# A change to a kernel

A Trainium2 kernel in raw Bass. Each change is traced through the code before it is run; then its result is given, and at the end why.

## The inputs

From the reference program:

~~~python
kernel_name = 'mk_dlrm_tower_d1_rec_r8_9929d6'
~~~

The reference program's inputs, by name, type and shape:

~~~text
dense_ctx: float32 [1024, 16]
ids: int32 [1024, 32]
tbl_0: float32 [12500, 32]
tbl_1: float32 [1250, 32]
tbl_2: float32 [125000, 32]
tbl_3: float32 [12500, 32]
tbl_4: float32 [12500, 32]
tbl_5: float32 [12500, 32]
tbl_6: float32 [1000, 32]
tbl_7: float32 [125000, 32]
tbl_8: float32 [125000, 32]
tbl_9: float32 [12500, 32]
tbl_10: float32 [1000, 32]
tbl_11: float32 [1000, 32]
tbl_12: float32 [1000, 32]
tbl_13: float32 [1000, 32]
tbl_14: float32 [1000, 32]
tbl_15: float32 [1250, 32]
tbl_16: float32 [125000, 32]
tbl_17: float32 [1250, 32]
tbl_18: float32 [1000, 32]
tbl_19: float32 [125000, 32]
tbl_20: float32 [125000, 32]
tbl_21: float32 [125000, 32]
tbl_22: float32 [1000, 32]
tbl_23: float32 [1250, 32]
tbl_24: float32 [1250, 32]
tbl_25: float32 [12500, 32]
tbl_26: float32 [1250, 32]
tbl_27: float32 [1250, 32]
tbl_28: float32 [1000, 32]
tbl_29: float32 [1000, 32]
tbl_30: float32 [1000, 32]
tbl_31: float32 [1250, 32]
W_top1: float32 [145, 512]
b_top1: float32 [512]
W_top2: float32 [512, 256]
b_top2: float32 [256]
W_top3: float32 [256, 1]
L0_rec_W0: float32 [128, 1024]
L0_rec_b0: float32 [128]
L0_rec_W1: float32 [128, 2048]
L0_rec_b1: float32 [128]
L0_rec_W2: float32 [1, 2048]
L0_rec_b2: float32 [1]
~~~

## The kernel

This version passes the check below.

~~~python
from contextlib import ExitStack
import concourse.bass as bass
from concourse import mybir
F32 = mybir.dt.float32
F32R = mybir.dt.float32r
I32 = mybir.dt.int32
ALU = mybir.AluOpType
ACT = mybir.ActivationFunctionType
AX_X = mybir.AxisListType.X
P = 128
BANK = 512
BATCH, FIELDS, DIM = 1024, 32, 32
HID = 64
CHUNK = 1024
ROWS = CHUNK // DIM
CHUNKS = BATCH * DIM // CHUNK
QUADS = P // FIELDS
PART = CHUNK // QUADS
GATHERS = PART // DIM
ROLLS = 4
H_ROLL = 16
UNROLL = 4
PAIR = 2
PAIRS0 = ROLLS // PAIR
PAIRS1 = ROLLS
RING = 3
SPLIT_RING = 2
DENSE = 16
TOP1, TOP2 = 512, 256
M1, M2 = TOP1 // P, TOP2 // P
BATCH_HALVES = BATCH // BANK
def x_shift(quad, b):
    return ROLLS * quad + b
def first0(c):
    return (c - 1) * (PAIRS0 + PAIRS1) + PAIRS0 if not isinstance(c, int) or c > 0 else 0
def first1(c):
    return c * (PAIRS0 + PAIRS1) + PAIRS0 + (0 if is_last(c) else PAIRS0)
def slot0(c):
    return first0(c) % RING if isinstance(c, int) else first0(1) % RING
def slot1(c):
    return first1(c) % RING if isinstance(c, int) else first1(1) % RING
def is_last(c):
    return isinstance(c, int) and c == CHUNKS - 1
def is_first(c):
    return isinstance(c, int) and c == 0
def not_first(c, n=1):
    return not isinstance(c, int) or c >= n
def y_partition(j):
    return FIELDS * j
assert (PAIRS0 + PAIRS1) % RING == 0 and PAIRS1 % SPLIT_RING == 0
def build_tower(nc, gather_ids, row_base, table, w0, w0_swapped, w1_whole, w1_split, w2, b0, b1, b2,
                dense_t, wt1a, wt1b, bt1, wt2, bt2, wt3, out):
    with ExitStack() as ctx:
        def sb(name, shape, dt=F32):
            return ctx.enter_context(nc.sbuf_tensor(name, shape, dt))
        def psum(name, cols):
            return ctx.enter_context(nc.psum_tensor(name, [P, cols], F32))
        def sem(name):
            return ctx.enter_context(nc.semaphore(name))
        eye_dram = nc.dram_tensor("eye_dram", [QUADS * FIELDS], F32).ap()
        x_dram = nc.dram_tensor("x_dram", [CHUNKS, 2, FIELDS, CHUNK], F32).ap()
        w0_sb = sb("w0_sb", [P, ROLLS, P])
        w16_sb = sb("w16_sb", [P, QUADS, P], F32R)
        w1_sb = sb("w1_sb", [P, PAIRS1 * PAIR, P])
        w1_hi = sb("w1_hi", [P, PAIRS1 * PAIR, P], F32R)
        w1_lo = sb("w1_lo", [P, PAIRS1 * PAIR, P], F32R)
        w2_sb = sb("w2_sb", [P, 2, P])
        b0_sb = sb("b0_sb", [P, 1])
        b1_sb = sb("b1_sb", [P, 1])
        b2_sb = sb("b2_sb", [P, 1])
        eye_row = sb("eye_row", [1, QUADS * FIELDS])
        quad_ones = sb("quad_ones", [P, FIELDS])
        wt1a_sb = sb("wt1a_sb", [P, TOP1])
        wt1b_sb = sb("wt1b_sb", [P, TOP1])
        wt2_sb = sb("wt2_sb", [P, M1, TOP2])
        wt3_sb = sb("wt3_sb", [P, M2])
        bt1_sb = sb("bt1_sb", [P, M1])
        bt2_sb = sb("bt2_sb", [P, M2])
        ids_sb = sb("ids_sb", [P, CHUNKS * GATHERS], I32)
        base_sb = sb("base_sb", [P, UNROLL * GATHERS], I32)
        rows_sb = sb("rows_sb", [P, UNROLL * GATHERS], I32)
        table_warm = sb("table_warm", [P, 1])
        gathered = sb("gathered", [P, UNROLL, PART])
        x_part16 = sb("x_part16", [P, 2, PART])
        x_base = sb("x_base", [P, 2, CHUNK])
        x_roll = sb("x_roll", [P, 2, ROLLS, CHUNK])
        h_roll = sb("h_roll", [P, 2, ROLLS, CHUNK])
        raw16 = sb("raw16", [P, PART])
        hi16 = sb("hi16", [P, PART], F32R)
        lo16 = sb("lo16", [P, PART], F32R)
        prod = sb("prod", [P, RING, PAIR, CHUNK])
        raw = sb("raw", [P, PAIR, CHUNK])
        prod_hi = sb("prod_hi", [P, SPLIT_RING, PAIR, CHUNK], F32R)
        prod_lo = sb("prod_lo", [P, SPLIT_RING, PAIR, CHUNK], F32R)
        direct = sb("direct", [P, 2, CHUNK])
        h2 = sb("h2", [P, 2, BANK])
        h2x = sb("h2x", [P, UNROLL, PART])
        z2_sb = sb("z2_sb", [P, PART])
        z2_sum = sb("z2_sum", [P, CHUNKS // UNROLL * (PART // DIM)])
        top_a = sb("top_a", [P, BATCH])
        top_b = sb("top_b", [P, BATCH])
        early = h_roll[:, 1, 0:3, :].rearrange("p a (t n) -> p (a t) n", n=P)
        w0_swap, w16_raw, w16_swap, w16_rest = [early[:, 4 * k:4 * (k + 1), :] for k in range(4)]
        w1_raw = early[:, 16:24, :]
        mlp1 = h_roll[:, 0, :, :]
        mlp1_hi = prod_hi[:, :, :, :].rearrange("p s k n -> p (s k) n")
        mlp1_lo = prod_lo[:, :, :, :].rearrange("p s k n -> p (s k) n")
        wt2_hi = w1_hi[:, :, :].rearrange("p t n -> p (t n)").rearrange("p (k n) -> p k n", n=TOP2)
        wt2_lo = w1_lo[:, :, :].rearrange("p t n -> p (t n)").rearrange("p (k n) -> p k n", n=TOP2)
        mlp2 = x_roll[:, 0, 0:M2, :]
        y_sb = direct[:, 0, 0:BANK]
        z0_ps = psum("z0_ps", CHUNK)
        z1_ps = psum("z1_ps", CHUNK)
        u_ps = psum("u_ps", PART)
        z2_ps = psum("z2_ps", PART)
        mlp_ps = psum("mlp_ps", 2 * BANK)
        mlp_banks = [t[:, k * BANK:(k + 1) * BANK] for t in (z0_ps, mlp_ps, z1_ps) for k in range(2)]
        ids_loaded = sem("ids_loaded")
        rows_made = sem("rows_made")
        gather_done = [sem(f"gather_done{u}") for u in range(UNROLL)]
        x_stored = [sem(f"x_stored{s}") for s in range(2)]
        x_base_loaded = [sem(f"x_base_loaded{s}") for s in range(2)]
        x_part16_loaded = [sem(f"x_part16_loaded{s}") for s in range(2)]
        x_roll_loaded = [[sem(f"x_roll_loaded{s}_{b}") for b in range(ROLLS)] for s in range(2)]
        w0_loaded = sem("w0_loaded")
        w1_loaded = sem("w1_loaded")
        biases_loaded = sem("biases_loaded")
        mlp_loaded = sem("mlp_loaded")
        w16_loaded = sem("w16_loaded")
        w0_ready = sem("w0_ready")
        w16_summed = sem("w16_summed")
        w16_hi_ready = sem("w16_hi_ready")
        w16_rest_ready = sem("w16_rest_ready")
        w16_rest_placed = sem("w16_rest_placed")
        w16_ready = sem("w16_ready")
        w1_hi_ready = sem("w1_hi_ready")
        w1_ready = sem("w1_ready")
        eye_zeroed = sem("eye_zeroed")
        eye_made = sem("eye_made")
        eye_stored = sem("eye_stored")
        ones_ready = sem("ones_ready")
        top_b_zeroed = sem("top_b_zeroed")
        raw16_ready = sem("raw16_ready")
        hi16_ready = sem("hi16_ready")
        lo16_ready = sem("lo16_ready")
        pairs16_used = sem("pairs16_used")
        first_tile_ready = sem("first_tile_ready")
        prod_ready = sem("prod_ready")
        prod_used = sem("prod_used")
        raw_ready = sem("raw_ready")
        hi_ready = sem("hi_ready")
        lo_ready = sem("lo_ready")
        split_used = sem("split_used")
        u_done = sem("u_done")
        z2_done = sem("z2_done")
        h1_ready = sem("h1_ready")
        h1_rolled = [[sem(f"h1_rolled{s}_{a}") for a in range(1, ROLLS)] for s in range(2)]
        direct0_ready = sem("direct0_ready")
        direct1_ready = sem("direct1_ready")
        h2_ready = sem("h2_ready")
        h2x_ready = sem("h2x_ready")
        direct_summed = sem("direct_summed")
        z2_relu = sem("z2_relu")
        z2_summed = sem("z2_summed")
        z2_row = [sem(f"z2_row{j}") for j in range(BATCH_HALVES)]
        mlp_done = sem("mlp_done")
        mlp_relu = sem("mlp_relu")
        mlp1_rounded = sem("mlp1_rounded")
        mlp1_split = sem("mlp1_split")
        wt2_hi_ready = sem("wt2_hi_ready")
        wt2_ready = sem("wt2_ready")
        y_ready = [sem(f"y_ready{j}") for j in range(BATCH_HALVES)]
        y_stored = sem("y_stored")
        def wait(eng, s, value):
            if not isinstance(value, int) or value > 0:
                eng.wait_ge(s, value)
        def settled(eng, value):
            return value if isinstance(value, int) else eng.snap(eng.to_reg(value))
        def over_chunks(eng, step):
            groups = CHUNKS // UNROLL
            for u in range(UNROLL):
                step(u, u, 0)
            with eng.Fori(1, groups - 1) as group:
                for u in range(UNROLL):
                    step(group * UNROLL + u, u, group)
            for u in range(UNROLL):
                step((groups - 1) * UNROLL + u, u, groups - 1)
        def row_of_z2(eng, j, u):
            groups = CHUNKS // UNROLL // BATCH_HALVES
            rows = PART // DIM
            sums = slice(j * groups * rows, (j + 1) * groups * rows)
            row = top_b[0:1, u * BATCH // UNROLL:(u + 1) * BATCH // UNROLL].rearrange("p (q g) -> p q g", q=QUADS)
            eng.dma_start(row[:, :, sums], z2_sum[FIELDS * u:FIELDS * u + QUADS, sums]).then_inc(z2_row[j], 16)
        def half_batch(top, j):
            cols = BATCH // (UNROLL * QUADS) // BATCH_HALVES
            return top.rearrange("p (a g) -> p a g", a=UNROLL * QUADS)[:, :, j * cols:(j + 1) * cols]
        block = ctx.enter_context(nc.Block())
        @block.gpsimd
        def _(pool):
            nc.gpsimd.memset(eye_row[:, :], 0.0).then_inc(eye_zeroed, 1)
            pool.wait_ge(eye_zeroed, 1)
            nc.gpsimd.memset(eye_row[:, 0:(QUADS - 1) * (FIELDS + 1) + 1:FIELDS + 1], 1.0).then_inc(eye_made, 1)
            pool.wait_ge(ids_loaded, 32)
            def gather_group(group):
                cols = UNROLL * GATHERS
                made = settled(pool, group + 1)
                freed = [0 if isinstance(group, int) else settled(pool, (group - 1) * UNROLL + u + 1)
                         for u in range(UNROLL)]
                for u in range(UNROLL):
                    wait(pool, gather_done[u], 16 * GATHERS * group)
                nc.gpsimd.tensor_tensor(rows_sb[:, :], ids_sb[:, bass.ds(group * cols, cols)], base_sb[:, :],
                                        ALU.add).then_inc(rows_made, 1)
                pool.wait_ge(ids_loaded, 32)
                pool.wait_ge(rows_made, made)
                for u in range(UNROLL):
                    pool.wait_ge(ids_loaded, 32)
                    wait(pool, h2x_ready, freed[u])
                    for g in range(GATHERS):
                        col = u * GATHERS + g
                        nc.gpsimd.indirect_dma_start(
                            gathered[:, u, g * DIM:(g + 1) * DIM], None, table,
                            bass.IndirectOffsetOnAxis(ap=rows_sb[:, col:col + 1], axis=0),
                        ).then_inc(gather_done[u], 16)
            gather_group(0)
            with pool.Fori(1, CHUNKS // UNROLL) as group:
                gather_group(group)
        @block.sync
        def _(sp):
            def store_x(c, u, group):
                at = c * (2 * FIELDS * CHUNK)
                sp.wait_ge(gather_done[u], (group + 1) * (16 * GATHERS))
                for copy in range(2):
                    to = bass.AP(x_dram.tensor, at + copy * (FIELDS * CHUNK),
                                 [[CHUNK, FIELDS], [PART, QUADS], [1, PART]])
                    sp.dma_start(to, gathered[:, u, :]).then_inc(x_stored[u % 2], 16)
            def load_x(c, u):
                s = u % 2
                at = c * (2 * FIELDS * CHUNK)
                reuses = not_first(c, 2)
                stored = settled(sp, 16 * (c - s + 2))
                if reuses:
                    before = settled(sp, c - 1)
                    products0_before = settled(sp, first0(c - 2) + PAIRS0)
                    products1_before = [settled(sp, first1(c - 2) + b + 1) for b in range(ROLLS)]
                sp.wait_ge(x_stored[s], stored)
                if reuses:
                    sp.wait_ge(prod_ready, products0_before)
                sp.dma_start(x_base[:, s, :], bass.AP(x_dram.tensor, at, [[CHUNK, FIELDS], [0, QUADS], [1, CHUNK]])
                             ).then_inc(x_base_loaded[s], 16)
                for b in range(ROLLS):
                    if reuses:
                        sp.wait_ge(prod_ready, products1_before[b])
                        if b == 0 and is_first(c - 2):
                            sp.wait_ge(raw_ready, 1)
                    src = bass.AP(x_dram.tensor, at + x_shift(0, b) * CHUNK,
                                  [[CHUNK, FIELDS], [x_shift(1, 0) * CHUNK, QUADS], [1, CHUNK]])
                    sp.dma_start(x_roll[:, s, b, :], src).then_inc(x_roll_loaded[s][b], 16)
                if reuses:
                    sp.wait_ge(raw16_ready, before)
                sp.dma_start(x_part16[:, s, :], bass.AP(x_dram.tensor, at + FIELDS // 2 * CHUNK,
                                                        [[CHUNK, FIELDS], [PART, QUADS], [1, PART]])
                             ).then_inc(x_part16_loaded[s], 16)
            def step(c, u, group):
                store_x(c, u, group)
                load_x(c, u)
            sp.dma_start(ids_sb[:, :], gather_ids).then_inc(ids_loaded, 16)
            sp.wait_ge(eye_made, 1)
            sp.dma_start(eye_dram.rearrange("(o n) -> o n", o=1), eye_row[:, :]).then_inc(eye_stored, 16)
            sp.wait_ge(eye_stored, 16)
            sp.dma_start(quad_ones[:, :], bass.AP(eye_dram.tensor, 0, [[0, FIELDS], [FIELDS, QUADS], [1, FIELDS]])
                         ).then_inc(ones_ready, 16)
            over_chunks(sp, step)
            sp.wait_ge(top_b_zeroed, 1)
            for j in range(BATCH_HALVES):
                sp.wait_ge(z2_summed, CHUNKS // UNROLL // BATCH_HALVES * (j + 1))
                for u in range(UNROLL):
                    if j < BATCH_HALVES - 1 or u % 2 == 1:
                        row_of_z2(sp, j, u)
        @block.vector
        def _(dve):
            nc.vector.memset(top_b[:, :], 0.0).then_inc(top_b_zeroed, 1)
            dve.wait_ge(w0_loaded, 32)
            nc.vector.tensor_tensor(w0_sb[:, :, :], w0_sb[:, :, :], w0_swap, ALU.add).then_inc(w0_ready, 1)
            dve.wait_ge(w16_loaded, 32)
            nc.vector.tensor_tensor(w16_raw, w16_raw, w16_swap, ALU.add).then_inc(w16_summed, 1)
            dve.wait_ge(w16_summed, 1)
            nc.vector.tensor_copy(w16_sb[:, :, :], w16_raw).then_inc(w16_hi_ready, 1)
            dve.wait_ge(w16_hi_ready, 1)
            nc.vector.tensor_tensor(w16_rest, w16_raw, w16_sb[:, :, :], ALU.subtract).then_inc(w16_rest_ready, 1)
            def twice(ap):
                return ap.unsqueeze(1).to_broadcast([P, PAIR, CHUNK])
            def whole(n, slot, in0, in1):
                wait(dve, prod_used, n - RING + 1)
                nc.vector.tensor_tensor(prod[:, slot % RING, :, :], in0, in1, ALU.mult).then_inc(prod_ready, 1)
            def products0(c, u, group):
                s = u % 2
                dve.wait_ge(x_base_loaded[s], (c - s + 2) * 8)
                if is_first(c):
                    dve.wait_ge(x_roll_loaded[s][0], 16)
                    nc.vector.tensor_tensor(prod[:, 0, 0, :], x_base[:, s, :], x_roll[:, s, 0, :], ALU.mult
                                            ).then_inc(first_tile_ready, 1)
                    dve.wait_ge(x_roll_loaded[s][1], 16)
                    nc.vector.tensor_tensor(prod[:, 0, 1, :], x_base[:, s, :], x_roll[:, s, 1, :], ALU.mult
                                            ).then_inc(prod_ready, 1)
                for k in range(1 if is_first(c) else 0, PAIRS0):
                    for b in range(k * PAIR, (k + 1) * PAIR):
                        dve.wait_ge(x_roll_loaded[s][b], (c - s + 2) * 8)
                    whole(first0(c) + k, slot0(c) + k, twice(x_base[:, s, :]), x_roll[:, s, k * PAIR:(k + 1) * PAIR, :])
                dve.wait_ge(gather_done[u], (group + 1) * (16 * GATHERS))
                dve.wait_ge(x_part16_loaded[s], (c - s + 2) * 8)
                wait(dve, lo16_ready, c)
                nc.vector.tensor_tensor(raw16[:, :], gathered[:, u, :], x_part16[:, s, :], ALU.mult
                                        ).then_inc(raw16_ready, 1)
            def split_rest16(c):
                dve.wait_ge(hi16_ready, c + 1)
                wait(dve, pairs16_used, c)
                nc.vector.tensor_tensor(lo16[:, :], raw16[:, :], hi16[:, :], ALU.subtract).then_inc(lo16_ready, 1)
            def split_product(c, u, b):
                s = u % 2
                if b == 0:
                    for a in range(PAIR, ROLLS):
                        dve.wait_ge(h1_rolled[s][a - 1], (c - s + 2) * 16)
                wait(dve, lo_ready, c * PAIRS1 + b)
                nc.vector.tensor_tensor(raw[:, :, :], h_roll[:, s, PAIR:2 * PAIR, :], twice(x_roll[:, s, b, :]),
                                        ALU.mult).then_inc(raw_ready, 1)
            def split_rest(c, b):
                dve.wait_ge(hi_ready, c * PAIRS1 + b + 1)
                slot = b % SPLIT_RING
                nc.vector.tensor_tensor(prod_lo[:, slot, :, :], raw[:, :, :], prod_hi[:, slot, :, :], ALU.subtract
                                        ).then_inc(lo_ready, 1)
            def layer2(c, u, group):
                dve.wait_ge(u_done, c + 1)
                wait(dve, z2_done, group)
                nc.vector.tensor_tensor(h2x[:, u, :], u_ps[:, :], gathered[:, u, :], ALU.mult).then_inc(h2x_ready, 1)
            def sum_direct(c, u, group):
                dve.wait_ge(direct0_ready, c + 1)
                dve.wait_ge(direct1_ready, c + 1)
                rows = PART // DIM
                sums = top_a[:, u * BATCH // UNROLL:(u + 1) * BATCH // UNROLL].rearrange("p (q g) -> p q g", q=QUADS)
                nc.vector.tensor_reduce(sums[:, :, bass.ds(group * rows, rows)],
                                        direct[:, u % 2, :].rearrange("p (q r d) -> p q r d", q=QUADS, d=DIM),
                                        AX_X, ALU.add).then_inc(direct_summed, 1)
            def sum_z2(group):
                dve.wait_ge(z2_relu, group + 1)
                cols = PART // DIM
                nc.vector.tensor_reduce(z2_sum[:, bass.ds(group * cols, cols)],
                                        z2_sb[:, :].rearrange("p (r d) -> p r d", d=DIM),
                                        AX_X, ALU.add).then_inc(z2_summed, 1)
            def step(c, u, group):
                s = u % 2
                if not is_last(c):
                    products0(c + 1, (u + 1) % UNROLL, group if u < UNROLL - 1 else group + 1)
                dve.wait_ge(h1_ready, 2 * (c + 1))
                dve.wait_ge(h1_rolled[s][0], (c - s + 2) * 16)
                for b in range(ROLLS):
                    split_last = b == 0 and is_first(c)
                    if not split_last:
                        split_product(c, u, b)
                    if b == 0 and not is_last(c):
                        split_rest16(c + 1)
                    whole(first1(c) + b, slot1(c) + b, h_roll[:, s, 0:PAIR, :], twice(x_roll[:, s, b, :]))
                    if split_last:
                        split_product(c, u, b)
                    if b == 1 and not_first(c):
                        sum_direct(c - 1, (u - 1) % UNROLL, group if u else group - 1)
                    split_rest(c, b)
                    if b == 1 and not_first(c):
                        layer2(c - 1, (u - 1) % UNROLL, group if u else group - 1)
                    if b == 3 and u == 1 and not_first(c, UNROLL):
                        sum_z2(group - 1)
            dve.wait_ge(w16_rest_placed, 16)
            nc.vector.tensor_copy(w16_sb[:, :, :], w16_raw).then_inc(w16_ready, 1)
            products0(0, 0, 0)
            split_rest16(0)
            dve.wait_ge(w1_loaded, 48)
            nc.vector.tensor_copy(w1_hi[:, :, :], w1_raw).then_inc(w1_hi_ready, 1)
            dve.wait_ge(w1_hi_ready, 1)
            nc.vector.tensor_tensor(w1_lo[:, :, :], w1_raw, w1_hi[:, :, :], ALU.subtract).then_inc(w1_ready, 1)
            over_chunks(dve, step)
            layer2(CHUNKS - 1, UNROLL - 1, CHUNKS // UNROLL - 1)
            sum_direct(CHUNKS - 1, UNROLL - 1, CHUNKS // UNROLL - 1)
            sum_z2(CHUNKS // UNROLL - 1)
            dve.wait_ge(mlp_loaded, 16 * 7)
            dve.wait_ge(split_used, CHUNKS * PAIRS1)
            nc.vector.tensor_copy(wt2_hi, wt2_sb[:, :, :]).then_inc(wt2_hi_ready, 1)
            dve.wait_ge(wt2_hi_ready, 1)
            nc.vector.tensor_tensor(wt2_lo, wt2_sb[:, :, :], wt2_hi, ALU.subtract).then_inc(wt2_ready, 1)
            for n in range(BATCH_HALVES * M1):
                j, m = divmod(n, M1)
                cols = slice(j * BANK, (j + 1) * BANK)
                dve.wait_ge(mlp1_rounded, n + 1)
                nc.vector.tensor_tensor(mlp1_lo[:, m, cols], mlp1[:, m, cols], mlp1_hi[:, m, cols], ALU.subtract
                                        ).then_inc(mlp1_split, 1)
            n = BATCH_HALVES * (M1 + M2) + 1
            dve.wait_ge(mlp_done, n + 1)
            p = y_partition(1)
            nc.vector.tensor_copy(y_sb[p:p + 1, :], mlp_banks[n % len(mlp_banks)][p:p + 1, :]).then_inc(y_ready[1], 1)
        @block.tensor
        def _(pe):
            def mm(*args, **kw):
                return nc.tensor.matmul(*args, **kw)
            def over_banks(ps, weights, tile, start=False, stop=False):
                for j in range(CHUNK // BANK):
                    cols = slice(j * BANK, (j + 1) * BANK)
                    last = mm(ps[:, cols], weights, tile[:, cols], start=start, stop=stop)
                return last
            def whole(ps, n, slot, weights, start=False, stop=False):
                first = isinstance(n, int) and n == 0
                pe.wait_ge(first_tile_ready if first else prod_ready, 1 if first else n + 1)
                over_banks(ps, weights[:, 0, :], prod[:, slot % RING, 0, :], start=start)
                if first:
                    pe.wait_ge(prod_ready, 1)
                return over_banks(ps, weights[:, 1, :], prod[:, slot % RING, 1, :], stop=stop).then_inc(prod_used, 1)
            def split(ps, c, b, stop=False):
                pe.wait_ge(lo_ready, c * PAIRS1 + b + 1)
                slot = b % SPLIT_RING
                for k in range(PAIR):
                    t = b * PAIR + k
                    over_banks(ps, w1_hi[:, t, :], prod_hi[:, slot, k, :])
                    over_banks(ps, w1_hi[:, t, :], prod_lo[:, slot, k, :])
                    last = over_banks(ps, w1_lo[:, t, :], prod_hi[:, slot, k, :], stop=stop and k == PAIR - 1)
                return last.then_inc(split_used, 1)
            def layer0(c, u):
                wait(pe, h1_ready, 2 * c)
                wait(pe, direct0_ready, c)
                for k in range(PAIRS0):
                    whole(z0_ps, first0(c) + k, slot0(c) + k, w0_sb[:, k * PAIR:(k + 1) * PAIR, :], start=k == 0)
            def layer0_pairs16(c):
                pe.wait_ge(lo16_ready, c + 1)
                for q in range(QUADS):
                    cols = slice(q * PART, (q + 1) * PART)
                    mm(z0_ps[:, cols], w16_sb[:, q, :], hi16[:, :], start=False, stop=False)
                    last = mm(z0_ps[:, cols], w16_sb[:, q, :], lo16[:, :], start=False,
                              stop=(q + 1) * PART % BANK == 0)
                last.then_inc(pairs16_used, 1)
            def layer2_u(c, u):
                pe.wait_ge(h2_ready, 2 * (c + 1))
                wait(pe, h2x_ready, c)
                for t in range(2):
                    last = mm(u_ps[:, :], w2_sb[:, t, :], h2[:, u % 2, t * PART:(t + 1) * PART],
                              start=t == 0, stop=t == 1)
                last.then_inc(u_done, 1)
            def layer2_sum(h2x_count, z2_relu_count):
                pe.wait_ge(h2x_ready, h2x_count)
                wait(pe, z2_relu, z2_relu_count)
                for u in range(UNROLL):
                    last = mm(z2_ps[FIELDS * u:FIELDS * (u + 1), :], quad_ones[:, :], h2x[:, u, :],
                              start=True, stop=True)
                last.then_inc(z2_done, 1)
            def step(c, u, group):
                if not is_last(c):
                    layer0(c + 1, (u + 1) % UNROLL)
                    layer0_pairs16(c + 1)
                wait(pe, h2_ready, 2 * c)
                wait(pe, direct1_ready, c)
                for b in range(ROLLS):
                    whole(z1_ps, first1(c) + b, slot1(c) + b, w1_sb[:, b * PAIR:(b + 1) * PAIR, :], start=b == 0)
                    split(z1_ps, c, b, stop=b == ROLLS - 1)
                    if b == 0 and not_first(c):
                        layer2_u(c - 1, (u - 1) % UNROLL)
                    if b == 2 and u == 0 and not_first(c):
                        layer2_sum(c, group - 1)
            pe.wait_ge(w0_ready, 1)
            layer0(0, 0)
            pe.wait_ge(w16_ready, 1)
            layer0_pairs16(0)
            pe.wait_ge(w1_ready, 1)
            pe.wait_ge(ones_ready, 16)
            over_chunks(pe, step)
            banks = len(mlp_banks)
            def free_bank(n):
                wait(pe, mlp_relu, n - banks + 1)
                return mlp_banks[n % banks]
            def top1_a(n):
                j, m = divmod(n, M1)
                mm(free_bank(n), wt1a_sb[:, m * P:(m + 1) * P], half_batch(top_a[:, :], j),
                   start=True, stop=False)
            def top1_b(n):
                j, m = divmod(n, M1)
                mm(mlp_banks[n % banks], wt1b_sb[:, m * P:(m + 1) * P], half_batch(top_b[:, :], j),
                   start=False, stop=True).then_inc(mlp_done, 1)
            pe.wait_ge(mlp_loaded, 16 * 7)
            pe.wait_ge(direct0_ready, CHUNKS)
            pe.wait_ge(h1_ready, 2 * CHUNKS)
            pe.wait_ge(direct_summed, CHUNKS // BATCH_HALVES)
            pe.wait_ge(z2_row[0], 16 * UNROLL)
            for n in range(M1):
                if n == 1:
                    layer2_u(CHUNKS - 1, UNROLL - 1)
                if n == M1 - 1:
                    layer2_sum(CHUNKS, CHUNKS // UNROLL - 1)
                top1_a(n)
                top1_b(n)
            pe.wait_ge(h2_ready, 2 * CHUNKS)
            pe.wait_ge(direct_summed, CHUNKS)
            for n in range(M1, 2 * M1):
                top1_a(n)
            pe.wait_ge(z2_row[1], 16 * UNROLL)
            for n in range(M1, 2 * M1):
                top1_b(n)
            n = BATCH_HALVES * M1
            pe.wait_ge(wt2_ready, 1)
            for j in range(BATCH_HALVES):
                cols = slice(j * BANK, (j + 1) * BANK)
                for m in range(M2):
                    to = free_bank(n)
                    outs = slice(m * P, (m + 1) * P)
                    for k in range(M1):
                        pe.wait_ge(mlp1_split, j * M1 + k + 1)
                        mm(to, wt2_hi[:, k, outs], mlp1_hi[:, k, cols], start=k == 0, stop=False)
                        mm(to, wt2_hi[:, k, outs], mlp1_lo[:, k, cols], start=False, stop=False)
                        last = mm(to, wt2_lo[:, k, outs], mlp1_hi[:, k, cols], start=False, stop=k == M1 - 1)
                    last.then_inc(mlp_done, 1)
                    n += 1
            to = [free_bank(n + j) for j in range(BATCH_HALVES)]
            for k in range(M2):
                pe.wait_ge(mlp_relu, BATCH_HALVES * M1 + (BATCH_HALVES - 1) * M2 + k + 1)
                for j in range(BATCH_HALVES):
                    p = y_partition(j)
                    last = mm(to[j][p:p + 1, :], wt3_sb[:, k:k + 1], mlp2[:, k, j * BANK:(j + 1) * BANK],
                              start=k == 0, stop=k == M2 - 1)
                    if k == M2 - 1:
                        last.then_inc(mlp_done, 1)
        @block.scalar
        def _(act):
            act.dma_start(base_sb[:, :], row_base).then_inc(ids_loaded, 16)
            act.dma_start(b0_sb[:, :], b0).then_inc(biases_loaded, 16)
            act.dma_start(w0_sb[:, :, :], w0[:, 0:ROLLS, :]).then_inc(w0_loaded, 16)
            act.dma_start(w0_swap, w0_swapped[:, 0:ROLLS, :]).then_inc(w0_loaded, 16)
            act.dma_start(w16_raw, w0[:, ROLLS:, :]).then_inc(w16_loaded, 16)
            act.dma_start(w16_swap, w0_swapped[:, ROLLS:, :]).then_inc(w16_loaded, 16)
            act.dma_start(b1_sb[:, :], b1).then_inc(biases_loaded, 16)
            act.dma_start(b2_sb[:, :], b2).then_inc(biases_loaded, 16)
            act.dma_start(w1_raw, w1_split).then_inc(w1_loaded, 16)
            act.dma_start(w1_sb[:, :, :], w1_whole).then_inc(w1_loaded, 16)
            act.dma_start(w2_sb[:, :, :], w2).then_inc(w1_loaded, 16)
            act.dma_start(wt1a_sb[:, :], wt1a).then_inc(mlp_loaded, 16)
            act.dma_start(wt1b_sb[:, :], wt1b).then_inc(mlp_loaded, 16)
            act.dma_start(wt2_sb[:, :, :], wt2).then_inc(mlp_loaded, 16)
            act.dma_start(wt3_sb[:, :], wt3).then_inc(mlp_loaded, 16)
            act.dma_start(bt1_sb[:, :], bt1).then_inc(mlp_loaded, 16)
            act.dma_start(bt2_sb[:, :], bt2).then_inc(mlp_loaded, 16)
            act.wait_ge(top_b_zeroed, 1)
            act.dma_start(top_b[1:1 + DENSE, :], dense_t).then_inc(mlp_loaded, 16)
            def relu0(c, u):
                s = u % 2
                act.wait_ge(pairs16_used, c + 1)
                if not_first(c, 2):
                    act.wait_ge(prod_ready, first1(c - 2) + PAIRS1)
                for half in range(2):
                    nc.scalar.activation(h_roll[half * HID:(half + 1) * HID, s, 0, :], z0_ps[0:HID, :], ACT.Relu,
                                         bias=b0_sb[0:HID, :]).then_inc(h1_ready, 1)
                wait(act, direct_summed, c - 1)
                nc.scalar.activation(direct[0:HID, s, :], z0_ps[HID:P, :], ACT.Relu,
                                     bias=b0_sb[HID:P, :]).then_inc(direct0_ready, 1)
                act.wait_ge(h1_ready, 2 * (c + 1))
                for a in range(1, ROLLS):
                    r = H_ROLL * a
                    act.dma_start(h_roll[0:P - r, s, a, :], h_roll[r:P, s, 0, :]).then_inc(h1_rolled[s][a - 1], 16)
                    act.dma_start(h_roll[P - r:P, s, a, :], h_roll[0:r, s, 0, :]).then_inc(h1_rolled[s][a - 1], 16)
            def relu1(c, u):
                s = u % 2
                act.wait_ge(split_used, (c + 1) * PAIRS1)
                wait(act, u_done, c - 1)
                for half in range(2):
                    nc.scalar.activation(h2[half * HID:(half + 1) * HID, s, :],
                                         z1_ps[0:HID, half * BANK:(half + 1) * BANK], ACT.Relu,
                                         bias=b1_sb[0:HID, :]).then_inc(h2_ready, 1)
                nc.scalar.activation(direct[HID:P, s, :], z1_ps[HID:P, :], ACT.Relu,
                                     bias=b1_sb[HID:P, :]).then_inc(direct1_ready, 1)
            def relu2(done, summed):
                act.wait_ge(z2_done, done)
                wait(act, z2_summed, summed)
                nc.scalar.activation(z2_sb[:, :], z2_ps[:, :], ACT.Relu, bias=b2_sb[:, :]).then_inc(z2_relu, 1)
            def round_products(c, b):
                act.wait_ge(raw_ready, c * PAIRS1 + b + 1)
                wait(act, split_used, c * PAIRS1 + b + 1 - SPLIT_RING)
                nc.scalar.copy(prod_hi[:, b % SPLIT_RING, :, :], raw[:, :, :]).then_inc(hi_ready, 1)
            def round_pairs16(c):
                act.wait_ge(raw16_ready, c + 1)
                wait(act, pairs16_used, c)
                nc.scalar.copy(hi16[:, :], raw16[:, :]).then_inc(hi16_ready, 1)
            def step(c, u, group):
                if not is_last(c):
                    round_pairs16(c + 1)
                round_products(c, 0)
                if not_first(c):
                    relu1(c - 1, (u - 1) % UNROLL)
                round_products(c, 1)
                if not is_last(c):
                    relu0(c + 1, (u + 1) % UNROLL)
                round_products(c, 2)
                round_products(c, 3)
                if u == 0 and not_first(c):
                    relu2(group, group - 1)
            act.wait_ge(biases_loaded, 48)
            nc.scalar.activation(table_warm[:, :], b0_sb[:, :], ACT.Relu)
            act.wait_ge(w16_rest_ready, 1)
            act.dma_start(w16_raw[P // 2:P, :, :], w16_rest[P // 2:P, :, :]).then_inc(w16_rest_placed, 16)
            round_pairs16(0)
            relu0(0, 0)
            over_chunks(act, step)
            relu1(CHUNKS - 1, UNROLL - 1)
            def relu_mlp(n, to, bias):
                act.wait_ge(mlp_done, n + 1)
                nc.scalar.activation(to, mlp_banks[n % len(mlp_banks)], ACT.Relu, bias=bias).then_inc(mlp_relu, 1)
            act.wait_ge(mlp_loaded, 16 * 7)
            act.wait_ge(prod_ready, first1(CHUNKS - 1) + PAIRS1)
            def round_mlp1(n):
                j, m = divmod(n, M1)
                cols = slice(j * BANK, (j + 1) * BANK)
                act.wait_ge(mlp_relu, n + 1)
                nc.scalar.copy(mlp1_hi[:, m, cols], mlp1[:, m, cols]).then_inc(mlp1_rounded, 1)
            act.wait_ge(split_used, CHUNKS * PAIRS1)
            for n in range(BATCH_HALVES * M1):
                if n == M1 // 2:
                    relu2(CHUNKS // UNROLL, CHUNKS // UNROLL - 1)
                j, m = divmod(n, M1)
                relu_mlp(n, mlp1[:, m, j * BANK:(j + 1) * BANK], bt1_sb[:, m:m + 1])
                if n == M1 // 2:
                    act.wait_ge(z2_summed, CHUNKS // UNROLL)
                    for u in range(0, UNROLL, 2):
                        row_of_z2(act, BATCH_HALVES - 1, u)
                if n > 0:
                    round_mlp1(n - 1)
            round_mlp1(BATCH_HALVES * M1 - 1)
            for j in range(BATCH_HALVES):
                for m in range(M2):
                    n = BATCH_HALVES * M1 + j * M2 + m
                    relu_mlp(n, mlp2[:, m, j * BANK:(j + 1) * BANK], bt2_sb[:, m:m + 1])
            n = BATCH_HALVES * (M1 + M2)
            act.wait_ge(mlp_done, n + 1)
            nc.scalar.copy(y_sb[0:1, :], mlp_banks[n % len(mlp_banks)][0:1, :]).then_inc(y_ready[0], 1)
            for j in range(BATCH_HALVES):
                act.wait_ge(y_ready[j], 1)
                p = y_partition(j)
                act.dma_start(half_batch(out.rearrange("b o -> o b"), j),
                              y_sb[p:p + 1, :].rearrange("p (a g) -> p a g", a=UNROLL * QUADS)).then_inc(y_stored, 16)
            act.wait_ge(y_stored, 16 * BATCH_HALVES)
def lay_out(inputs):
    import numpy as np
    a = {k: np.asarray(v) for k, v in inputs.items()}
    tables = [a[f"tbl_{f}"] for f in range(FIELDS)]
    first_row = np.cumsum([0] + [t.shape[0] for t in tables[:-1]]).astype(np.int32)
    r = np.arange(P)
    i, quad = r // QUADS, r % QUADS
    arrays = {"table": np.concatenate(tables, axis=0)}
    arrays["gather_ids"] = a["ids"].reshape(UNROLL, QUADS, CHUNKS // UNROLL, GATHERS, FIELDS).transpose(4, 1, 2, 0, 3).reshape(P, -1)
    arrays["row_base"] = np.repeat(first_row[i][:, None], UNROLL * GATHERS, axis=1)
    w0 = a["L0_rec_W0"].reshape(P, FIELDS, FIELDS)
    w0_tiles = np.zeros((P, ROLLS + QUADS, P), w0.dtype)
    w0_swapped = np.zeros_like(w0_tiles)
    for b in range(ROLLS):
        j = (i + x_shift(quad, b)) % FIELDS
        w0_tiles[:, b, :] = w0[:, i, j].T
        keep = r[i != j]
        w0_swapped[keep, b, :] = w0[:, j[keep], i[keep]].T
    low = np.arange(FIELDS // 2)
    for q in range(QUADS):
        for rows in (QUADS * low + q, QUADS * (low + FIELDS // 2) + q):
            w0_tiles[rows, ROLLS + q, :] = w0[:, low, low + FIELDS // 2].T
            w0_swapped[rows, ROLLS + q, :] = w0[:, low + FIELDS // 2, low].T
    arrays["w0"], arrays["w0_swapped"] = w0_tiles, w0_swapped
    w1 = a["L0_rec_W1"].reshape(P, HID, FIELDS)
    for name, copies in (("w1_whole", range(0, PAIR)), ("w1_split", range(PAIR, ROLLS))):
        arrays[name] = np.stack([w1[:, (r + H_ROLL * k) % HID, (i + x_shift(quad, b)) % FIELDS].T
                                 for b in range(ROLLS) for k in copies], axis=1)
    w2 = a["L0_rec_W2"].reshape(HID, FIELDS)
    w2_tiles = np.zeros((P, 2, P), w2.dtype)
    for q in range(QUADS):
        half, t = divmod(q, 2)
        w2_tiles[half * HID:(half + 1) * HID, t, q::QUADS] = w2
    arrays["w2"] = w2_tiles
    arrays["b0"], arrays["b1"] = a["L0_rec_b0"][:, None], a["L0_rec_b1"][:, None]
    arrays["b2"] = np.repeat(a["L0_rec_b2"][:, None], P, axis=0)
    arrays["dense_t"] = a["dense_ctx"].T
    arrays["wt1a"] = a["W_top1"][:P]
    arrays["wt1b"] = np.pad(a["W_top1"][P:], ((0, P - 1 - DENSE), (0, 0)))
    arrays["bt1"] = a["b_top1"].reshape(M1, P).T
    arrays["wt2"] = a["W_top2"].reshape(M1, P, TOP2).transpose(1, 0, 2)
    arrays["bt2"] = a["b_top2"].reshape(M2, P).T
    arrays["wt3"] = a["W_top3"].reshape(M2, P).T
    return {k: np.ascontiguousarray(v) for k, v in arrays.items()}
_ORDER = ["gather_ids", "row_base", "table", "w0", "w0_swapped", "w1_whole", "w1_split", "w2", "b0", "b1", "b2",
          "dense_t", "wt1a", "wt1b", "bt1", "wt2", "bt2", "wt3"]
def kernel(**inputs):
    import numpy as _np
    import concourse.bacc as _bacc
    from concourse import mybir as _mybir
    from concourse.bass_utils import run_bass_kernel_spmd as _run
    nc = _bacc.Bacc("TRN2", target_bir_lowering=False, num_devices=1)
    laid = lay_out(inputs)
    arrays, args = {}, []
    for name in _ORDER:
        arrays[f"in_{name}"] = laid[name]
        args.append(nc.dram_tensor(f"in_{name}", laid[name].shape, _mybir.dt.from_np(laid[name].dtype),
                                   kind="ExternalInput").ap())
    out = nc.dram_tensor("out_y", (BATCH, 1), _mybir.dt.from_np(_np.dtype("float32")), kind="ExternalOutput").ap()
    build_tower(nc, *args, out)
    r = _run(nc, [arrays], core_ids=[0])
    return r.results[0]["out_y"]
~~~

## The check

Each version is built for the chip and then run in the instruction-level simulator with its race detector on. The run must end, and the outputs must be finite and agree with the reference within bounds. A version can fail by a data race, a semaphore race, a deadlock, NaN or inf, wrong values, a read of memory that it has not written, or a refusal by the build. The simulator fills memory that was never written with NaN and refuses most reads of bytes that still belong to an earlier tile.

## Change 1, to the kernel above

~~~diff
--- before.py
+++ after.py
@@ -142,6 +142,7 @@
         top_b_zeroed = sem("top_b_zeroed")
         raw16_ready = sem("raw16_ready")
         hi16_ready = sem("hi16_ready")
+        minus16_ready = sem("minus16_ready")
         lo16_ready = sem("lo16_ready")
         pairs16_used = sem("pairs16_used")
         first_tile_ready = sem("first_tile_ready")
@@ -201,29 +202,41 @@
             pool.wait_ge(eye_zeroed, 1)
             nc.gpsimd.memset(eye_row[:, 0:(QUADS - 1) * (FIELDS + 1) + 1:FIELDS + 1], 1.0).then_inc(eye_made, 1)
             pool.wait_ge(ids_loaded, 32)
-            def gather_group(group):
+            def make_rows(group):
                 cols = UNROLL * GATHERS
-                made = settled(pool, group + 1)
-                freed = [0 if isinstance(group, int) else settled(pool, (group - 1) * UNROLL + u + 1)
-                         for u in range(UNROLL)]
                 for u in range(UNROLL):
                     wait(pool, gather_done[u], 16 * GATHERS * group)
                 nc.gpsimd.tensor_tensor(rows_sb[:, :], ids_sb[:, bass.ds(group * cols, cols)], base_sb[:, :],
                                         ALU.add).then_inc(rows_made, 1)
+            def gather(u, made, freed):
                 pool.wait_ge(ids_loaded, 32)
                 pool.wait_ge(rows_made, made)
+                wait(pool, h2x_ready, freed)
+                for g in range(GATHERS):
+                    col = u * GATHERS + g
+                    nc.gpsimd.indirect_dma_start(
+                        gathered[:, u, g * DIM:(g + 1) * DIM], None, table,
+                        bass.IndirectOffsetOnAxis(ap=rows_sb[:, col:col + 1], axis=0),
+                    ).then_inc(gather_done[u], 16)
+            def add_raw16(rounded):
+                pool.wait_ge(ids_loaded, 32)
+                pool.wait_ge(minus16_ready, rounded)
+                nc.gpsimd.dma_start(lo16[:, :], raw16[:, :], accum_op=ALU.add).then_inc(lo16_ready, 16)
+            make_rows(0)
+            for u in range(UNROLL):
+                gather(u, 1, 0)
+            for c in range(2):
+                add_raw16(c + 1)
+            with pool.Fori(0, CHUNKS // UNROLL - 1) as group:
+                freed = [settled(pool, group * UNROLL + u + 1) for u in range(UNROLL)]
+                rounded = [settled(pool, group * UNROLL + u + 3) for u in range(UNROLL)]
+                made = settled(pool, group + 2)
+                make_rows(group + 1)
                 for u in range(UNROLL):
-                    pool.wait_ge(ids_loaded, 32)
-                    wait(pool, h2x_ready, freed[u])
-                    for g in range(GATHERS):
-                        col = u * GATHERS + g
-                        nc.gpsimd.indirect_dma_start(
-                            gathered[:, u, g * DIM:(g + 1) * DIM], None, table,
-                            bass.IndirectOffsetOnAxis(ap=rows_sb[:, col:col + 1], axis=0),
-                        ).then_inc(gather_done[u], 16)
-            gather_group(0)
-            with pool.Fori(1, CHUNKS // UNROLL) as group:
-                gather_group(group)
+                    add_raw16(rounded[u])
+                    gather(u, made, freed[u])
+            for c in range(CHUNKS - 2, CHUNKS):
+                add_raw16(c + 1)
         @block.sync
         def _(sp):
             def store_x(c, u, group):
@@ -308,13 +321,9 @@
                     whole(first0(c) + k, slot0(c) + k, twice(x_base[:, s, :]), x_roll[:, s, k * PAIR:(k + 1) * PAIR, :])
                 dve.wait_ge(gather_done[u], (group + 1) * (16 * GATHERS))
                 dve.wait_ge(x_part16_loaded[s], (c - s + 2) * 8)
-                wait(dve, lo16_ready, c)
+                wait(dve, lo16_ready, 16 * c)
                 nc.vector.tensor_tensor(raw16[:, :], gathered[:, u, :], x_part16[:, s, :], ALU.mult
                                         ).then_inc(raw16_ready, 1)
-            def split_rest16(c):
-                dve.wait_ge(hi16_ready, c + 1)
-                wait(dve, pairs16_used, c)
-                nc.vector.tensor_tensor(lo16[:, :], raw16[:, :], hi16[:, :], ALU.subtract).then_inc(lo16_ready, 1)
             def split_product(c, u, b):
                 s = u % 2
                 if b == 0:
@@ -356,8 +365,6 @@
                     split_last = b == 0 and is_first(c)
                     if not split_last:
                         split_product(c, u, b)
-                    if b == 0 and not is_last(c):
-                        split_rest16(c + 1)
                     whole(first1(c) + b, slot1(c) + b, h_roll[:, s, 0:PAIR, :], twice(x_roll[:, s, b, :]))
                     if split_last:
                         split_product(c, u, b)
@@ -371,7 +378,6 @@
             dve.wait_ge(w16_rest_placed, 16)
             nc.vector.tensor_copy(w16_sb[:, :, :], w16_raw).then_inc(w16_ready, 1)
             products0(0, 0, 0)
-            split_rest16(0)
             dve.wait_ge(w1_loaded, 48)
             nc.vector.tensor_copy(w1_hi[:, :, :], w1_raw).then_inc(w1_hi_ready, 1)
             dve.wait_ge(w1_hi_ready, 1)
@@ -426,7 +432,8 @@
                 for k in range(PAIRS0):
                     whole(z0_ps, first0(c) + k, slot0(c) + k, w0_sb[:, k * PAIR:(k + 1) * PAIR, :], start=k == 0)
             def layer0_pairs16(c):
-                pe.wait_ge(lo16_ready, c + 1)
+                pe.wait_ge(hi16_ready, c + 1)
+                pe.wait_ge(lo16_ready, 16 * (c + 1))
                 for q in range(QUADS):
                     cols = slice(q * PART, (q + 1) * PART)
                     mm(z0_ps[:, cols], w16_sb[:, q, :], hi16[:, :], start=False, stop=False)
@@ -579,6 +586,7 @@
             def round_pairs16(c):
                 act.wait_ge(raw16_ready, c + 1)
                 wait(act, pairs16_used, c)
+                nc.scalar.mul(lo16[:, :], raw16[:, :], -1.0).then_inc(minus16_ready, 1)
                 nc.scalar.copy(hi16[:, :], raw16[:, :]).then_inc(hi16_ready, 1)
             def step(c, u, group):
                 if not is_last(c):
~~~

### Trace

1. Hunks in order.
- A semaphore `minus16_ready` is added.
- Pool: `gather_group` becomes `make_rows` and `gather`. `add_raw16` is new: an accumulating DMA from `raw16` (F32) into `lo16` (F32R), with `lo16_ready` += 16. The loop is now Fori(0, 7) with a peeled head and tail.
- DVE: the `raw16` write waits for `lo16_ready` at 16*c. `split_rest16` is gone with both of its calls and its waits on `hi16_ready` and `pairs16_used`.
- PE: `layer0_pairs16` waits for `hi16_ready` c+1 and `lo16_ready` 16*(c+1).
- ACT: `round_pairs16` first writes `lo16` as -1.0 * `raw16`, with `minus16_ready` += 1, and then copies `raw16` to `hi16`.

2. Pool loop counts. CHUNKS = 1024*32/1024 = 32, with 8 groups and GATHERS = 256/32 = 8. The head makes rows 0, gathers chunks 0..3 and adds chunks 0 and 1. Trip g, u adds with a threshold of 4g+u+3, which is chunk 4g+u+2, then gathers chunk 4g+4+u. For g=0, u=0 that is add chunk 2, gather chunk 4. For g=3, u=2 it is add 16, gather 18. The last trip, g=6, u=3, is add 29, gather 31. The tail adds chunks 30 and 31. Every chunk is added once and gathered once.

3. Rows. `make_rows(group + 1)` waits for each `gather_done[u]` at 128*(group+1). Groups 0..group have been gathered by then, so the overwrite of `rows_sb` follows the last reader. `made` = group+2 matches the count of `rows_made`. The first gathers use made = 1, which also matches.

4. Does Pool's new order deadlock? Before gather c+4, Pool waits for `minus16_ready` c+3. That needs `raw16` of chunk c+2, which DVE writes in step(c+1) from gather c+2, already issued. The ACT mul for c+2 needs `pairs16_used` c+2, given by PE in step(c). The gather then waits for `h2x_ready` c+1, which DVE's `layer2(c)` gives in step(c+1). Neither needs gather c+4. At the head, add 0 needs only `raw16` of chunk 0; add 1 needs `raw16` of chunk 1 and PE's `layer0_pairs16(0)`, which needs add 0. No cycle appears. At the tail, adds 30 and 31 need only gathers that have been issued.

5. Does the DMA count of `lo16_ready` mix two transfers? Add c+1 needs minus16 c+2, hence `raw16` of c+1, hence DVE's wait for 16*(c+1). Only one of these DMAs is in flight, so each 16 means one landed transfer.

6. Operand legality and arithmetic. The Trainium skill's "DMA: Bandwidth & Descriptors" ties accumulate and cast, a float32r destination included, to GpSimd, and `nc.gpsimd.dma_start` is that path. Both tensors are in SBUF with [128, 256] patterns. The ACT write rounds -raw to F32R, which should be -hi because rounding is symmetric in sign; adding raw leaves raw - hi, as before. Whether the builder objects to cast and accumulate together is not shown.

7. `lo16` accesses. The mul for chunk c waits for `pairs16_used` c, so PE has finished reading chunk c-1, and PE had waited for the DMA of c-1. The DMA of chunk c waits for `minus16_ready` c+1, so its read-modify-write starts after the mul. PE waits for 16*(c+1). The same page warns about accumulates beside other accesses; these waits fence both sides.

8. `hi16` accesses. PE now names `hi16_ready` c+1 before reading, and the copy to `hi16` follows the `pairs16_used` wait. Both directions are covered.

9. `raw16` accesses. It now has three parties: the DVE write, the two ACT reads, and the DMA read. The next DVE write waits only for `lo16_ready` 16*c. That covers the DMA of c-1 and, through `minus16_ready` c, the mul. Does it cover `nc.scalar.copy(hi16[:, :], raw16[:, :])`? The copy is issued after the mul, and nothing on the path minus16 → DMA → `lo16_ready` waits for it. The removed `split_rest16` waited for `hi16_ready` on DVE itself, and that wait went with it. Another path has to be looked for.

10. Middle trip: the write of `raw16` for chunk c+1, in DVE step(c). The copy for chunk c sits at the start of ACT step(c-1), ahead of `round_products(c-1, 0)`. DVE step(c-1) ran `split_rest(c-1, 0)`, which waits for `hi_ready` 4(c-1)+1. ACT is strict FIFO, so that increment follows the `hi16` copy of chunk c. The steady state is ordered for every c ≥ 1, through the last write (chunk 31, in step(30)).

11. First trip: the write of `raw16` for chunk 1, in `products0(1, ...)` at the start of DVE step(0). The copy for chunk 0 is in ACT's prologue. DVE waits since `raw16` of chunk 0:
- `w1_loaded` 48: DMAs issued by ACT before that copy, so no help.
- `w1_hi_ready`: DVE's own.
- `x_base_loaded[1]`, `x_roll_loaded[1]`, `x_part16_loaded[1]`, `gather_done[1]`: SP and Pool, whose loads for chunk 1 wait for nothing from ACT's copy.
- `prod_used`: first0(1) = 2, so n=2 gives 0 and n=3 gives 1. The count 1 comes from PE's first pair in `layer0(0)`, ahead of `layer0_pairs16(0)` and its `hi16_ready` wait.
- `lo16_ready` 16: the DMA, behind the mul only.
The first `h1_ready` wait comes after `products0(1)`. No edge runs from the copy's read of chunk 0 to DVE's overwrite of `raw16`.

12. By time, the copy would usually end before a DMA with a fixed cost of about 2 µs reports, so values would likely be right. The order is still accidental, and a detector that goes by semaphores reports it. The passing code shows that such cases matter: `if b == 0 and is_first(c - 2): sp.wait_ge(raw_ready, 1)` closes just such a first-chunk exception.

13. Weighing. Counts, slots, arithmetic and progress hold. The one fault is the write-after-read on `raw16` between DVE's chunk 1 product and ACT's `hi16` copy of chunk 0, unordered on every schedule. A builder refusal of the accumulate with cast is a lesser risk. The forecast is a data race on `raw16`.

Verdict before the run: it fails with a data race (chance of passing: 21 in 100).

### Result

The version failed with a data race.

~~~text
RaceCondition: Single-core race (core 0)
WRITE(raw16) without proper synchronization with prior op READ(raw16) which is Activation instruction #22, but this WRITE is only synchronized with Activation instructions through #21.
Prior Instruction I-3038 : ACT TensorCopy out=[dt.float32r@hi16_set:[[256, 128], [1, 256]]] in=[dt.float32@raw16_set:[[256, 128], [1, 256]]]  update:S[hi16_ready]++1
Current Instruction I-818 : DVE TensorTensor wait:S[lo16_ready]>=16 out=[dt.float32@raw16_set:[[256, 128], [1, 256]]] in=[dt.float32@gathered_set+256:[[1024, 128], [1, 256]], dt.float32@x_part16_set+256:[[512, 128], [1, 256]]] op=AluOpType.mult  update:S[raw16_ready]++1
~~~

## Trying a fix

Step 11 found this: I-3038 is ACT's `hi16` copy of chunk 0, and I-818 is DVE's chunk 1 write of `raw16`, whose `lo16_ready` >= 16 reaches ACT only through #21, short of #22. The repair is a `hi16_ready` wait beside it, at count c.

~~~diff
--- before.py
+++ after.py
@@ -323,4 +323,5 @@
                 dve.wait_ge(x_part16_loaded[s], (c - s + 2) * 8)
                 wait(dve, lo16_ready, 16 * c)
+                wait(dve, hi16_ready, c)
                 nc.vector.tensor_tensor(raw16[:, :], gathered[:, u, :], x_part16[:, s, :], ALU.mult
                                         ).then_inc(raw16_ready, 1)
~~~

Count c means the copies of chunks 0 to c-1 have ended, so DVE's write of chunk c follows every read by ACT. The copy of c-1 needs only what the mul before it needed, and DVE already waits behind that mul, so no cycle arises. The risk left is numerical: if the accumulating DMA rounds `raw16` to F32R before it adds, `lo16` becomes zero and the bounds may fail. A pass is more likely than not. Chance of passing: 77 in 100.

The patched version passed the check.

The pass confirms that `hi16_ready` was the missing edge and that the added wait brings no deadlock; this version was not run on a chip. The patch cures the fault and keeps the change whole. Its order is new only before chunk 1; step 10's path already orders later writes. A single wait for `hi16_ready` 1 after `products0(0, 0, 0)` would be another place. The pass shows the outputs within bounds, not how the DMA rounds.

## Why change 1 failed

The deciding rule, shown by the message and the code: an increment on ACT's mul covers that instruction and ACT's earlier compute instructions, not a later one. In the passing kernel `split_rest16(0)` made DVE wait for `hi16_ready` itself before the next write of `raw16`; the change removed that wait.

Harm on a chip is unclear. No semaphore orders the pair, but the DMA's fixed cost of about 2 µs would probably outlast a 256-element copy; not run.

The trace in hindsight. The forecast was right, and by the right cause. Step 9 found the missing edge and step 11 decided it, by listing DVE's waits before chunk 1's write; step 10 correctly limited the gap to the first chunk. Recounted: `first0(1)` = 2, so the counts for `prod_used` are 0, for which `wait` issues nothing, and 1; trip 3, u = 2 adds 16 and gathers 18; trip 6, u = 3 adds 29 and gathers 31.

Step 6 left open whether the builder takes an accumulate into F32R, and assumed sign-symmetric rounding. The patched version keeps both and passes, which settles the first for the builder and simulator, and shows only that the rounding stays within the check's bounds; neither is shown for the chip. Its pass also supports the progress argument of step 4. Step 12's timing estimate remains not run.

To carry over. When a direct wait is removed and its order is left to a chain of other waits, check which instruction of the reading engine carries the increment that starts the chain, and whether a later read of the same buffer is left out. Check the first chunk on its own, before the steady-state waits exist.
